# A change to a kernel

A Trainium2 kernel in raw Bass. Each change is traced through the code before it is run; then its result is given, and at the end why.

## The inputs

From the reference program:

~~~python
kernel_name = 'mk_early_fusion_embed_d1_tok_img768_r4_8785c7'
~~~

The reference program's inputs, by name, type and shape:

~~~text
x: float32 [64, 3, 224, 224]
x_txt: int32 [64, 77]
L0_tok_W: float32 [192, 768]
L0_tok_b: float32 [192]
L0_tok_class_token: float32 [192]
L0_tok_pos_emb: float32 [197, 192]
L0_txt_emb: float32 [8000, 192]
L0_txt_Wq: float32 [64, 192]
L0_txt_bq: float32 [192]
L0_txt_Wk: float32 [64, 192]
L0_txt_bk: float32 [192]
L0_txt_Wv: float32 [64, 192]
L0_txt_bv: float32 [192]
L0_txt_Wf: float32 [192, 192]
L0_txt_bf: float32 [192]
L0_txt_g1: float32 [192]
L0_txt_b1: float32 [192]
L0_txt_g2: float32 [192]
L0_txt_b2: float32 [192]
L0_attn_Wq: float32 [192, 256]
L0_attn_Wk: float32 [192, 256]
L0_attn_Wv: float32 [192, 256]
L0_attn_Wo: float32 [256, 192]
L0_attn_Wg: float32 [192, 192]
L0_ffn_ln_w: float32 [192]
L0_ffn_w_router: float32 [192, 16]
L0_ffn_wi: float32 [16, 192, 768]
L0_ffn_wo: float32 [16, 768, 192]
~~~

## The kernel

This version passes the check below. Parts that the changes do not touch are left out, as marked.

~~~python
from contextlib import ExitStack
import numpy as np
import concourse.bass as bass
from concourse import mybir
F32 = mybir.dt.float32
I32 = mybir.dt.int32
BF16 = mybir.dt.bfloat16
ALU = mybir.AluOpType
ACT = mybir.ActivationFunctionType
AX = mybir.AxisListType
ds = bass.ds
BATCH = 64
TXT = 77
IMG = 196
SEQ = 1 + IMG + TXT
D = 192
D0, D1 = 128, 64
# ... lines 18 to 20 left out
TH = 12
HD = D // TH
SLICE = D // 3
LAYERS = 2
HHALF = TH * TXT // 2
# ... lines 26 to 33 left out
NC_ = 3
PADT = C_OFF[2] + CH
KD = D // 96
AH, AD = 4, 64
DIM = AH * AD
AT0, AT1, AT2 = 0, SEQ, SEQ + (SEQ - C_OFF[1])
ATW = AT2 + C_LEN[2]
EXP = 16
# ... lines 42 to 50 left out
class Chain:
    def __init__(self, engine, sem):
        self.engine, self.sem, self.base, self.n = engine, sem, 0, 0
    def step(self, instruction):
        instruction.then_inc(self.sem, 1)
        self.n += 1
    def settle(self):
        self.engine.wait_ge(self.sem, self.base + self.n)
    def enter(self, offset):
        self.outer, self.base, self.n = (self.base + self.n, self.base + self.n + offset, 0)
        self.start = self.outer
    def leave(self, per_turn, turns):
        assert self.n == per_turn, self.n
        self.base, self.n = self.start + per_turn * turns, 0
class Scope:
    def __init__(self, nc, ctx, prefix):
        self.nc, self.ctx, self.prefix = nc, ctx, prefix
    def sb(self, name, shape, dt=F32):
        return self.ctx.enter_context(self.nc.sbuf_tensor(f"{self.prefix}_{name}", shape, dt))
    def ps(self, name, shape, dt=F32):
        return self.ctx.enter_context(self.nc.psum_tensor(f"{self.prefix}_{name}", shape, dt))
    def sem(self, name):
        return self.ctx.enter_context(self.nc.semaphore(f"{self.prefix}_{name}"))
def text_phase(nc, io, txt, ident, sems):
    with ExitStack() as ctx:
        S = Scope(nc, ctx, "t")
        S.sem = lambda name: sems.sem(f"t_{name}")
        h = S.sb("h", [128, 2, BATCH * TXT])
        ids = S.sb("ids", [TXT, BATCH], I32)
        ids_low = S.sb("ids_low", [TXT, BATCH])
        ids_wrapped = S.sb("ids_wrapped", [TXT, BATCH])
        ids_ok = S.sb("ids_ok", [TXT, BATCH], I32)
# ... lines 83 to 102 stand in the diff
        rstd = S.sb("rstd", [128, 2])
        minus_half = S.sb("minus_half", [128, 2])
        shift = S.sb("shift", [128, 2])
        aff1 = S.sb("aff1", [128, 2, 2])
        aff2 = S.sb("aff2", [128, 2, 2])
# ... lines 108 to 117 stand in the diff
        rows_turned, embedded, cleared = S.sem("rows_turned"), S.sem("embedded"), S.sem("cleared")
# ... lines 119 to 175 stand in the diff
            pool.wait_ge(const_ready, 1)
            pool.wait_ge(ids_ready, 1)
            with pool.Fori(0, BATCH // (2 * GATHERS)) as j:
                for par in range(2):
                    b = 2 * GATHERS * j + par * GATHERS
                    pool.wait_ge(rows_turned, b + GATHERS)
                    pool.tensor_copy(ids_now[:, par, :], ids_ok[:, ds(b, GATHERS)]).then_inc(ids_copied, 1)
                    pool.wait_ge(ids_copied, 2 * j + par + 1)
                    pool.sem_inc(passed_pool, 1)
                    for g in range(GATHERS):
                        pool.indirect_dma_start(
# ... lines 187 to 218 stand in the diff
                    pool.tensor_tensor(rstd[:], var_eps[:], minus_half[:], ALU.pow).then_inc(rstd_ready, 1)
# ... lines 220 to 255 stand in the diff
                    for par in range(2):
                        q = 2 * j + par
                        act.wait_ge(u_made, layer * FSTEPS + q + 1)
                        act.activation(tb[:, par, 0, :], h[:, 0, ds(q * FCOL, FCOL)], ACT.Identity,
                                       scale=aff1[:, 0, 0:1], bias=aff1[:, 1, 0:1])
                        act.activation(tb[0:D1, par, 1, :], h[0:D1, 1, ds(q * FCOL, FCOL)], ACT.Identity,
                                       scale=aff1[0:D1, 0, 1:2], bias=aff1[0:D1, 1, 1:2]).then_inc(t_ready, 1)
            act.wait_ge(aff2_ready, LAYERS + 1)
            with act.Fori(0, FSTEPS // 2) as j:
                for par in range(2):
                    q = 2 * j + par
                    act.wait_ge(y_stored, 4 * q + 4)
                    act.activation(tb[:, par, 0, :], h[:, 0, ds(q * FCOL, FCOL)], ACT.Identity,
                                   scale=aff2[:, 0, 0:1], bias=aff2[:, 1, 0:1])
                    act.activation(tb[0:D1, par, 1, :], h[0:D1, 1, ds(q * FCOL, FCOL)], ACT.Identity,
                                   scale=aff2[0:D1, 0, 1:2], bias=aff2[0:D1, 1, 1:2]).then_inc(y_ready, 1)
# ... lines 272 to 277 stand in the diff
                    pe.wait_ge(gathered[par], GATHERS * (16 * j + 16))
                    for g in range(GATHERS):
# ... lines 280 to 346 stand in the diff
                        lo, hi = tb[:, par, 0, :], tb[:, par, 1, :]
                        pe.matmul(ps_s[:, par, 0:FCOL], wf[:, 0, 0:D0], lo, start=True, stop=False)
                        pe.matmul(ps_s[:, par, 0:FCOL], wf[:, 1, 0:D0], hi, start=False, stop=True)
                        pe.matmul(ps_s[0:D1, 2 + par, 0:FCOL], wf[:, 0, D0:D], lo, start=True, stop=False)
                        pe.matmul(ps_s[0:D1, 2 + par, 0:FCOL], wf[:, 1, D0:D], hi, start=False, stop=True).then_inc(f_ready, 1)
            with pe.Fori(0, FSTEPS // 2) as j:
                for par in range(2):
                    pe.wait_ge(y_ready, 2 * j + par + 1)
                    for k in range(4):
                        t = slice(k * TXT, (k + 1) * TXT)
                        pe.wait_ge(y_stored, 8 * j + 4 * par + k + 7)
                        pe.transpose(ps_s[0:TXT, k % 2, 0:D0], tb[:, par, 0, t], ident[:])
                        pe.transpose(ps_s[0:TXT, k % 2, D0:D], tb[0:D1, par, 1, t], ident[0:D1, 0:D1]).then_inc(y_turned, 1)
# ... lines 360 to 370 stand in the diff
            ch.step(dve.tensor_scalar(ids_low[:], ids[:], 0.0, float(VOCAB), ALU.is_lt, ALU.mult))
            ch.settle()
# ... lines 373 to 378 stand in the diff
            ch.settle()
            with dve.Fori(0, BATCH // 2) as j:
                for par in range(2):
                    b = 2 * j + par
                    dve.wait_ge(rows_turned, b + 2 * GATHERS + 1)
                    dve.scalar_tensor_tensor(out=h[:, 0, cols(b)], in0=ps_s[:, par, 0:TXT], scalar=2.0,
                                             in1=pos[:, 0, :], op0=ALU.mult, op1=ALU.add)
                    dve.scalar_tensor_tensor(out=h[0:D1, 1, cols(b)], in0=ps_s[0:D1, par, TXT:2 * TXT], scalar=2.0,
# ... lines 387 to 427 stand in the diff
                ch.settle()
                dve.tensor_scalar(var_eps[:], mv[:, :, 1], BN_EPS, None, ALU.add).then_inc(var_ready, 1)
                dve.wait_ge(rstd_ready, n)
                ch.step(dve.tensor_tensor(aff[:, 0, :], vecs[:, which, :], rstd[:], ALU.mult))
                ch.settle()
# ... lines 433 to 455 stand in the diff
                        dve.wait_ge(f_ready, layer * FSTEPS + q + 1)
                        dve.scalar_tensor_tensor(out=h[:, 0, ds(q * FCOL, FCOL)], in0=ps_s[:, par, 0:FCOL], scalar=vecs[:, 0, 0:1],
                                                 in1=tb[:, par, 0, :], op0=ALU.add, op1=ALU.add)
                        dve.scalar_tensor_tensor(out=h[0:D1, 1, ds(q * FCOL, FCOL)], in0=ps_s[0:D1, 2 + par, 0:FCOL],
                                                 scalar=vecs[0:D1, 0, 1:2], in1=tb[0:D1, par, 1, :], op0=ALU.add,
                                                 op1=ALU.add).then_inc(u_made, 1)
# ... lines 462 to 473 stand in the diff
                    dve.wait_ge(y_turned, b + 1)
                    dve.tensor_copy(txt[:, ds(b, 1), :], ps_s[0:TXT, par, 0:D]).then_inc(y_stored, 1)
def carry(engine, sem):
    engine.sem_inc(sem, 1)
def fusion_phase(nc, io, out, txt, ident, rows_dram, table_dram, run, sems):
    with ExitStack() as ctx:
        S = Scope(nc, ctx, "f")
        S.sem = lambda name: sems.sem(f"f_{name}")
# ... lines 482 to 484 left out
        bias = S.sb("bias", [CH, 2, D])
        wq = S.sb("wq", [128, KD, DIM])
        wk = S.sb("wk", [128, KD, DIM])
        wv = S.sb("wv", [128, KD, DIM])
# ... lines 489 to 494 left out
        ones = S.sb("ones", [CH, CH], BF16)
# ... lines 496 to 510 left out
        qk = S.sb("qk", [128, 2, 4, PADT])
        va = S.sb("va", [128, 2, NC_, AH, AD + 1])
        th = S.sb("th", [CH, 2, NC_, D])
        at = S.sb("at", [128, AH, ATW])
# ... lines 515 to 525 left out
        first = S.sb("first", [CH, NC_])
# ... lines 527 to 530 left out
        slot = S.sb("slot", [CH, 2, NC_], I32)
        ob = S.sb("ob", [CH, 2, NC_, D])
        B = [S.ps(f"bank{n}", [128, 512]) for n in range(8)]
        loaded, made, filled = S.sem("loaded"), S.sem("made"), S.sem("filled")
# ... lines 535 to 537 left out
        (tok_done, h_ready, text_ready, var1, rstd1, ln1, xT_turned, xT_lo, xT_hi, qk_done, qk_read, fm,
         vg_done, vg_ready, at_done, masked, num_done, o_ready, oT_turned, oT_ready, oT_high, y_done, h2_ready,
         var2, rstd2, rms_ready, l_ready, normed, base_ready, nT_turned, nT_ready, lg_done, ex_in, ex_ready,
         rp_ready, hot_ready, cum_done, slots_ready, ob_ready, pool_chain, chain, passed_dve, passed_pool) = (S.sem(n) for n in (
# ... lines 542 to 546 left out
        LOADS = 12
        MADE = 14
        def turns(engine, turn):
            for i in range(8):
                turn(i, i % 4, True, i >= 1, i >= 2, i >= 3, i >= 4)
            with engine.Fori(0, BATCH // 4 - 3) as j:
                for k in range(4):
                    turn(4 * j + 8 + k, k, True, True, True, True, True)
            for i in range(BATCH - 4, BATCH + 4):
                turn(i, i % 4, i < BATCH, i - 1 < BATCH, i - 2 < BATCH, i - 3 < BATCH, True)
        passed_sp = S.sem("passed_sp")
# ... lines 558 to 560 left out
        def _(sp):
            sp.dma_start(wt[:], io["w_tok"]).then_inc(loaded, 16)
            sp.dma_start(posb[:], io["pos_emb"]).then_inc(loaded, 16)
            sp.dma_start(bias[:], io["tok_bias"]).then_inc(loaded, 16)
            for t, n in ((wq, "a_wq"), (wk, "a_wk"), (wv, "a_wv"), (wg, "a_wg")):
                sp.dma_start(t[:], io[n]).then_inc(loaded, 16)
            sp.dma_start(wo[:], io["a_wo"].rearrange("(k p) n -> p k n", p=128)).then_inc(loaded, 16)
            sp.dma_start(wr[:], io["w_router"]).then_inc(loaded, 16)
            sp.dma_start(lnw[:], io["ln_w"].partition_broadcast(CH)).then_inc(loaded, 16)
            sp.dma_start(mask[:], io["mask"]).then_inc(loaded, 16)
            sp.dma_start(rank[:], io["rank"]).then_inc(loaded, 16)
            sp.wait_ge(made, MADE)
            sp.dma_start(table_dram.rearrange("(p n) o -> p (n o)", p=128), pad_ids[:]).then_inc(filled, 16)
            def load_patches(b, p2):
                sp.wait_ge(tok_done, b + 1)
                carry(sp, passed_sp)
                sp.dma_start(xk[:, p2, :, :].rearrange("p k t -> p (k t)"),
                             io["patches"][ds(b, 1), :, :].rearrange("b p n -> (b p) n")).then_inc(xk_in[p2], 16)
# ... lines 579 to 601 left out
        def _(pool):
# ... lines 603 to 615 left out
            def turn(i, p4, a, b1, b2, c, d):
                p2 = p4 % 2
                if c:
                    pool.wait_ge(var2, i - 2)
                    pool.tensor_tensor(rs2[:], ve2[:], minus_half[:], ALU.pow).then_inc(rstd2, 1)
                    pool.wait_ge(rstd2, i - 2)
                    ch.step(pool.tensor_tensor(ms1[:], mv2[:, :, 1], rs2[:], ALU.mult))
                    ch.settle()
                    ch.step(pool.tensor_tensor(ms2[:], ms1[:], rs2[:], ALU.mult))
                    ch.settle()
                    carry(pool, passed_pool)
                    ch.step(pool.tensor_scalar(ms3[:], ms2[:], 1e-6, None, ALU.add))
                    ch.settle()
                    pool.tensor_tensor(rms[:], ms3[:], minus_half[:], ALU.pow).then_inc(rms_ready, 1)
                if a:
                    pool.wait_ge(var1, i + 1)
                    pool.tensor_tensor(rs1[:], ve1[:], minus_half[:], ALU.pow).then_inc(rstd1, 1)
                if c:
                    q = 1 - p2
                    pool.wait_ge(normed, i - 2)
                    pool.tensor_tensor(rt[:, q, :, D:2 * D], h[:, (p4 + 1) % 4, :, :], ln2[:], ALU.add).then_inc(base_ready, 1)
                if d:
                    pool.wait_ge(slots_ready, i - 2)
                    carry(pool, passed_pool)
                    for n in range(NC_):
                        rows = slice(0, C_LEN[n])
                        pool.indirect_dma_start(
                            out=table_dram, out_offset=bass.IndirectOffsetOnAxis(ap=slot[rows, p2, n:n + 1], axis=0),
                            in_=tid_i[rows, p2, n:n + 1], in_offset=None,
                            bounds_check=EXP * REGION - 1, oob_is_err=False).then_inc(slots_out[p2], 16)
                if c:
                    q = 1 - p2
                    pool.wait_ge(rp_ready, i - 2)
                    carry(pool, passed_pool)
                    for n in range(NC_):
                        mm = pool.tensor_scalar(ob[:, q, n, :], rt[:, q, n, 0:D], rt[:, q, n, 2 * D:2 * D + 1], None, ALU.mult)
                    ch.step(mm)
                    ch.settle()
                    pool.tensor_tensor(ob[:, q, :, :], ob[:, q, :, :], rt[:, q, :, D:2 * D], ALU.add).then_inc(ob_ready, 1)
# ... lines 655 to 657 left out
            done = ch.n
# ... lines 659 to 669 left out
        def _(act):
            act.wait_ge(made, MADE)
            def turn(i, p4, a, b1, b2, c, d):
                p2 = p4 % 2
                if a:
                    if not isinstance(i, int) or i >= 4:
                        act.wait_ge(l_ready, i - 3)
                        act.wait_ge(base_ready, i - 3)
                    act.activation(h[0:TXT, p4, 2, :], txt[:, ds(i, 1), :].rearrange("p b n -> p (b n)"), ACT.Copy).then_inc(text_ready, 1)
                if b1:
                    q = 1 - p2
                    for n in range(4):
                        act.wait_ge(qk_done, 4 * (i - 1) + n + 1)
                        act.wait_ge(fm, 4 * (i - 1) + n + 1)
                        act.activation(e_sb[:, n, :], B[3 + n][:, 0:SEQ], ACT.Exp)
                        act.activation(r_sb[:, n, :], B[3 + n][:, 0:SEQ], ACT.Relu).then_inc(qk_read, 1)
                if c:
                    act.wait_ge(nT_turned, i - 2)
                    act.activation(nT[0:96, 0, 0:SEQ], B[1][0:96, 0:SEQ], ACT.Copy)
                    act.activation(nT[0:96, 1, 0:SEQ], B[2][0:96, 0:SEQ], ACT.Copy).then_inc(nT_ready, 1)
                if b1:
                    act.wait_ge(vg_done, 4 * (i - 1) + 1)
                    act.activation(va[0:CH, q, 0:2, :, 0:AD], B[3][0:CH, :].rearrange("p (c h e) -> p c h e", c=2, h=AH), ACT.Copy).then_inc(vg_ready, 1)
                    act.wait_ge(vg_done, 4 * (i - 1) + 2)
                    act.activation(va[0:CH, q, 2, :, 0:AD], B[4][0:CH, 0:DIM].rearrange("p (h e) -> p h e", h=AH), ACT.Copy).then_inc(vg_ready, 1)
                    act.wait_ge(vg_done, 4 * (i - 1) + 3)
                    act.activation(th[:, q, 0:2, :], B[5][0:CH, 0:2 * D].rearrange("p (c n) -> p c n", c=2), ACT.Tanh, scale=0.5).then_inc(vg_ready, 1)
                    act.wait_ge(vg_done, 4 * (i - 1) + 4)
                    act.activation(th[:, q, 2, :], B[6][0:CH, 0:D], ACT.Tanh, scale=0.5).then_inc(vg_ready, 1)
                if a:
                    act.wait_ge(xT_turned, i + 1)
                    act.activation(xT[0:96, p2, 0, 0:SEQ], B[1][0:96, 0:SEQ], ACT.Copy).then_inc(xT_lo, 1)
                if b2:
                    act.wait_ge(oT_turned, i - 1)
                    act.activation(oT[:, 0, 0:SEQ], B[1][:, 0:SEQ], ACT.Copy).then_inc(oT_ready, 1)
                if c:
                    act.wait_ge(ex_in, i - 2)
                    act.activation(ex[:], less[:], ACT.Exp).then_inc(ex_ready, 1)
            turns(act, turn)
        @block.tensor
        def _(pe):
# ... lines 711 to 723 left out
            def turned(source):
# ... lines 725 to 859 left out
        def _(dve):
# ... lines 861 to 874 left out
            def turn(i, p4, a, b1, b2, c, d):
# ... lines 876 to 983 left out
                if c:
                    lg = B[7][0:CH, 0:NC_ * EXP].rearrange("p (c e) -> p c e", c=NC_)
                    wide = [CH, NC_, EXP]
# ... lines 987 to 1013 left out
            done = ch.n
# ... lines 1015 to 1023 left out
def moe_phase(nc, io, out, ident, rows_dram, table_dram, run, sems):
    with ExitStack() as ctx:
        S = Scope(nc, ctx, "m")
        S.sem = lambda name: sems.sem(f"m_{name}")
# ... lines 1028 to 1056 left out
        loaded, small, made, tiles_ready = S.sem("loaded"), S.sem("small"), S.sem("made"), S.sem("tiles_ready")
# ... lines 1058 to 1061 left out
        (x_turned, xa_ready, xr_ready, up_done, hT_lo, hT_hi, y_done, finished, chain, passed_sp, passed_pool) = (S.sem(n) for n in (
            "x_turned", "xa_ready", "xr_ready", "up_done", "hT_lo", "hT_hi", "y_done", "finished", "chain", "passed_sp", "passed_pool"))
# ... lines 1064 to 1210 left out
        def _(dve):
# ... lines 1212 to 1243 left out
            dve.sem_inc(tiles_ready, 1)
# ... lines 1245 to 1249 left out
            def x_copy(t):
                dve.wait_ge(x_turned, t + 1)
                dve.tensor_copy(xr[0:D1, :], ps_x[1][0:D1, 0:TILE])
                dve.tensor_copy(xr[D1:128, :], ps_x[1][0:D1, 0:TILE]).then_inc(xr_ready, 1)
            def finish(t, p, before):
# ... lines 1255 to 1257 left out
                dve.scalar_tensor_tensor(out=ob[:, p, :], in0=ps_y[:, 0:D], scalar=g[:, p, 2 * D:2 * D + 1], in1=g[:, p, D:2 * D],
                                         op0=ALU.mult, op1=ALU.add).then_inc(finished, 1)
# ... lines 1260 to 1277 left out
def build(nc, io, out):
    with ExitStack() as ctx:
        S = Scope(nc, ctx, "g")
        rows_dram = nc.dram_tensor("token_rows", [BATCH * SEQ, ROW], F32, kind="Internal").ap()
        table_dram = nc.dram_tensor("expert_table", [TABLE, 1], I32, kind="Internal").ap()
        ident = S.sb("ident", [128, 128])
        run = S.sb("run", [CH, EXP])
        made = S.sem("made")
        with nc.Block() as block:
            @block.gpsimd
            def _(pool):
                pool.memset(ident[:], 0.0).then_inc(made, 1)
# ... lines 1290 to 1298 left out
def layout(inputs):
# ... lines 1300 to 1306 left out
    pe[:, ::2] = np.sin(p / 2500 ** (2 * i / D)).T
    pe[:, 1::2] = np.cos(p / 2500 ** (2 * i / D)).T
    pos = np.zeros((128, 2, TXT), f)
# ... lines 1310 to 1320 stand in the diff
    r["Wf"][:, 0], r["Wf"][0:D1, 1] = a["L0_txt_Wf"][0:D0], a["L0_txt_Wf"][D0:D]
    vecs = np.zeros((128, 5, 2), f)
    for n, name in enumerate(("bf", "g1", "b1", "g2", "b2")):
# ... lines 1324 to 1330 stand in the diff
    patches[:, :, :, 1:1 + IMG] = x.transpose(0, 2, 1, 3)
    r["patches"] = patches.reshape(BATCH, 128, KP * 2 * CH)
    r["w_tok"] = a["L0_tok_W"].T.reshape(KP, 128, D).transpose(1, 0, 2)
# ... lines 1334 to 1336 left out
    tb = np.zeros((2 * CH, D), f)
    tb[0] = a["L0_tok_class_token"]
# ... lines 1339 to 1356 left out
def kernel(**inputs):
# ... lines 1358 to 1361 left out
    io = {k: nc.dram_tensor(f"in_{k}", v.shape, mybir.dt.from_np(v.dtype), kind="ExternalInput").ap()
# ... lines 1363 to 1367 left out
~~~

## The check

Each version is built for the chip and then run in the instruction-level simulator with its race detector on. The run must end, and the outputs must be finite and agree with the reference within bounds. A version can fail by a data race, a semaphore race, a deadlock, NaN or inf, wrong values, a read of memory that it has not written, or a refusal by the build. The simulator fills memory that was never written with NaN and refuses most reads of bytes that still belong to an earlier tile. The race detector takes semaphore waits and drains, with what follows from them, as order. Queue order serves between TensorE's matmuls and transposes, except in the row-tile case below; on another engine it does not order a compute instruction's write after an earlier compute instruction's read, whatever the distance. It also counts as data races, when nothing orders them, two engines on one PSUM bank and 32-partition quadrant, reads included; two matmuls from different row tiles of one tiling mode into one bank and quadrant; and two Pool instructions in which different Q7 cores both read or both write the same 16 partitions, the cores being counted from each operand's start partition. A wait on an engine's compute instruction covers its earlier compute instructions. Most reads of SBUF or PSUM bytes last written under another tensor's name are refused, padding included.

## Change 1, to the kernel above

~~~diff
--- before.py
+++ after.py
@@ -83,20 +83,22 @@
         ids_now = S.sb("ids_now", [TXT, 2, GATHERS], I32)
         rows = S.sb("rows", [TXT, 2, GATHERS, D])
         pos = S.sb("pos", [128, 2, TXT])
-        wqk = S.sb("wqk", [128, 2, 3, 128])
+        wqk = S.sb("wqk", [128, 3, 128])
+        qk_bias = S.sb("qk_bias", [128, 2, 3])
         wv = S.sb("wv", [128, D])
         wf = S.sb("wf", [128, 2, D])
         vecs = S.sb("vecs", [128, 5, 2])
-        hs = S.sb("hs", [128, 2, 3, 2 * TXT])
-        q_all = S.sb("q_all", [128, 3, 2 * TXT])
-        q_sb = S.sb("q", [128, 4, 2, 3, 2 * TXT])
+        hqk = S.sb("hqk", [128, 2, 2 * TXT])
+        hv = S.sb("hv", [128, 2, 2 * TXT])
+        q_sb = S.sb("q", [128, 2, 3, 2 * TXT])
         k_sb = S.sb("k", [128, 2, 3, 2 * TXT])
         v_sb = S.sb("v", [128, 4, 2 * D])
-        top = S.sb("top", [TXT, 4, 3])
-        rsum = S.sb("rsum", [TXT, 2, 4, 3])
-        rinv = S.sb("rinv", [TXT, 2, 4, 3])
-        probs = S.sb("probs", [128, 2, 4, 3, TXT])
-        pt = S.sb("pt", [128, TH, TXT])
+        one_cols = S.sb("one_cols", [128, 2, 32])
+        top = S.sb("top", [TXT, 2, 4, 3])
+        lowered = S.sb("lowered", [TXT, 2, 4, 3, TXT])
+        pt = S.sb("pt", [TXT, 2, TH, TXT])
+        inv = S.sb("inv", [128, 2 * TXT])
+        o_sb = S.sb("o", [128, 2, 2, TXT])
         stats = S.sb("stats", [128, 2, BATCH, 6])
         mv = S.sb("mv", [128, 2, 2])
         var_eps = S.sb("var_eps", [128, 2])
@@ -108,10 +110,11 @@
         tb = S.sb("tb", [128, 2, 2, FCOL])
         ps_s = S.ps("scores", [128, 4, 512])
         ps_pt = S.ps("probsT", [128, 2, 512])
-        ps_qk = S.ps("qk", [128, 512])
-        ps_o = S.ps("mixed", [128, 512])
-        v_ps = ps_s[0:TXT, 3, 3 * TXT:3 * TXT + D]
-        o_ps = ps_o[:, 0:2 * TXT].rearrange("p (c t) -> p c t", c=2)
+        ps_q = S.ps("q", [128, 512])
+        ps_k = S.ps("k", [128, 512])
+        SC = 3 * TXT
+        o_ps = ps_k[:, 0:2 * TXT]
+        d_ps = ps_k[:, 2 * TXT:4 * TXT]
         loaded, const_ready = S.sem("loaded"), S.sem("const_ready")
         ids_ready, ids_copied = S.sem("ids_ready"), S.sem("ids_copied")
         gathered = [S.sem("gathered0"), S.sem("gathered1")]
@@ -119,57 +122,42 @@
         aff1_ready, aff2_ready = S.sem("aff1_ready"), S.sem("aff2_ready")
         var_ready, rstd_ready = S.sem("var_ready"), S.sem("rstd_ready")
         base_low, base_high = S.sem("base_low"), S.sem("base_high")
-        staged, projected, k_made = S.sem("staged"), S.sem("projected"), S.sem("k_made")
-        q_made, q_in = S.sem("q_made"), [S.sem("q_in0"), S.sem("q_in1")]
-        v_projected, v_read = S.sem("v_projected"), S.sem("v_read")
-        inverted, keys_staged = S.sem("inverted"), S.sem("keys_staged")
-        scored, topped, exp_done, normed = S.sem("scored"), S.sem("topped"), S.sem("exp_done"), S.sem("normed")
-        turned, pt_ready, mixed, added, z_ready = (S.sem("turned"), S.sem("pt_ready"), S.sem("mixed"), S.sem("added"),
-                                                   S.sem("z_ready"))
+        staged, projected, q_made, k_made = S.sem("staged"), S.sem("projected"), S.sem("q_made"), S.sem("k_made")
+        v_projected, v_made = S.sem("v_projected"), S.sem("v_made")
+        scored, topped, lower_done, turned, exp_done = (S.sem("scored"), S.sem("topped"), S.sem("lower_done"), S.sem("turned"),
+                                                        S.sem("exp_done"))
+        mixed, inverted, divided, added, z_ready = (S.sem("mixed"), S.sem("inverted"), S.sem("divided"), S.sem("added"),
+                                                    S.sem("z_ready"))
         t_ready, f_ready, u_made, u_ready = S.sem("t_ready"), S.sem("f_ready"), S.sem("u_made"), S.sem("u_ready")
         y_ready, y_turned, y_stored = S.sem("y_ready"), S.sem("y_turned"), S.sem("y_stored")
         dve_chain, passed_dve, passed_pool = S.sem("dve_chain"), S.sem("passed_dve"), S.sem("passed_pool")
-        passed_sp = S.sem("passed_sp")
-        def cols(b):
-            return ds(b * TXT, TXT)
+        PAIRS = BATCH // 2
+        def cols(b, n=1):
+            return ds(b * TXT, n * TXT)
         def turns(engine, layer, turn):
-            n0, pair0, quad0 = layer * BATCH, layer * PAIRS, layer * (BATCH // 4)
+            n0, pair0 = layer * BATCH, layer * PAIRS
             for b in range(4):
-                turn(n0 + b, b, pair0 + b // 2, quad0 + b // 4, b)
+                turn(b, n0 + b, pair0 + b // 2, b)
             with engine.Fori(0, BATCH // 4 - 2) as j:
                 for k in range(4):
-                    turn(n0 + 4 * j + 4 + k, 4 * j + 4 + k, pair0 + 2 * j + 2 + k // 2, quad0 + j + 1, k)
-            for b in range(BATCH - 4, BATCH):
-                turn(n0 + b, b, pair0 + b // 2, quad0 + b // 4, b % 4)
-        def within(b, ahead):
-            return not isinstance(b, int) or b + ahead < BATCH
-        PAIRS = BATCH // 2
+                    turn(4 * j + 4 + k, 4 * j + (n0 + 4 + k), 2 * j + (pair0 + 2 + k // 2), k)
+            for b in range(BATCH - 4, BATCH + 3):
+                turn(b, n0 + b, pair0 + b // 2, b % 4)
+        def has(b, ahead):
+            return not isinstance(b, int) or 0 <= b + ahead < BATCH
         block = ctx.enter_context(nc.Block())
-        LOADS = 8
+        LOADS = 9
         @block.sync
         def _(sp):
             sp.dma_start(ids[:], io["ids"]).then_inc(loaded, 16)
             sp.dma_start(pos[:], io["pos"]).then_inc(loaded, 16)
             sp.dma_start(wqk[:], io["wqk"]).then_inc(loaded, 16)
+            sp.dma_start(qk_bias[:], io["qk_bias"]).then_inc(loaded, 16)
             sp.dma_start(wv[:], io["wv"]).then_inc(loaded, 16)
             sp.dma_start(wf[:], io["Wf"]).then_inc(loaded, 16)
             sp.dma_start(vecs[:], io["vecs"]).then_inc(loaded, 16)
-            sp.wait_ge(cleared, 6)
             for par in range(2):
-                sp.dma_start(hs[SLICE:SLICE + 1, par, :, :], io["ones"]).then_inc(loaded, 16)
-            def spread(pair, par):
-                sp.wait_ge(q_made, pair + 1)
-                carry(sp, passed_sp)
-                for r in range(4):
-                    g = slice(32 * r, 32 * r + 32)
-                    sp.dma_start(q_sb[g, r, par, :, :].rearrange("p c t -> p (c t)"),
-                                 q_all[g, :, :].rearrange("p c t -> p (c t)")).then_inc(q_in[par], 16)
-            def turn(n, b, pair, quad, p4):
-                if p4 % 2 == 0 and within(b, 2):
-                    spread(pair + 1, (p4 // 2 + 1) % 2)
-            with sp.Fori(0, LAYERS) as layer:
-                spread(layer * PAIRS, 0)
-                turns(sp, layer, turn)
+                sp.dma_start(hv[SLICE:SLICE + 1, par, :], io["ones"]).then_inc(loaded, 16)
         @block.gpsimd
         def _(pool):
             pool.memset(minus_half[:], -0.5).then_inc(const_ready, 1)
@@ -187,32 +175,27 @@
                             out=rows[:, par, g, :], out_offset=None, in_=io["emb"],
                             in_offset=bass.IndirectOffsetOnAxis(ap=ids_now[:, par, g:g + 1], axis=0),
                         ).then_inc(gathered[par], 16)
-            def stage(pair, first_batch, par):
-                c = ds(first_batch * TXT, 2 * TXT)
-                pool.tensor_copy(hs[0:SLICE, par, 1, :], h[SLICE:D0, 0, c]).then_inc(keys_staged, 1)
-                pool.wait_ge(keys_staged, pair + 1)
-                carry(pool, passed_pool)
-                pool.tensor_copy(hs[0:SLICE, par, 0, :], h[0:SLICE, 0, c])
-                pool.tensor_copy(hs[0:SLICE, par, 2, :], h[0:D1, 1, c]).then_inc(staged, 1)
-            def turn(n, b, pair, quad, p4):
-                if p4 % 2 and within(b, 4):
+            def stage(b, par):
+                pool.tensor_copy(hqk[:, par, :], h[:, 0, cols(b, 2)])
+                pool.tensor_copy(hv[0:SLICE, par, :], h[0:D1, 1, cols(b, 2)]).then_inc(staged, 1)
+            def turn(b, n, pair, k):
+                if k % 2 == 1 and has(b, 3):
+                    pool.wait_ge(projected, pair + 1)
                     pool.wait_ge(v_projected, n + 1)
-                    pool.wait_ge(normed, 4 * n)
                     carry(pool, passed_pool)
-                    stage(pair + 2, b + 3, p4 // 2)
-                for r in range(4):
-                    pool.wait_ge(inverted, 4 * n + r + 1)
-                    pool.tensor_tensor(probs[0:TXT, p4 % 2, r, :, :], probs[0:TXT, p4 % 2, r, :, :],
-                                       rinv[:, p4 % 2, r, :].unsqueeze(2).to_broadcast([TXT, 3, TXT]),
-                                       ALU.mult).then_inc(normed, 1)
-            with pool.Fori(0, LAYERS) as layer:
+                    stage(b + 3, k // 2)
+                if has(b, -2):
+                    pool.wait_ge(divided, n - 1)
+                    carry(pool, passed_pool)
+                    c = cols(b - 2)
+                    pool.tensor_tensor(h[:, 0, c], h[:, 0, c], o_sb[:, k % 2, 0, :], ALU.add)
+                    pool.tensor_tensor(h[0:D1, 1, c], h[0:D1, 1, c], o_sb[0:D1, k % 2, 1, :], ALU.add).then_inc(added, 1)
+            for layer in range(LAYERS):
                 pool.wait_ge(base_low, layer + 1)
                 pool.wait_ge(base_high, layer + 1)
                 carry(pool, passed_pool)
-                stage(layer * PAIRS, 0, 0)
-                pool.wait_ge(staged, layer * PAIRS + 1)
-                carry(pool, passed_pool)
-                stage(layer * PAIRS + 1, 2, 1)
+                stage(0, 0)
+                stage(2, 1)
                 turns(pool, layer, turn)
                 for k in range(2):
                     pool.wait_ge(var_ready, 2 * layer + k + 1)
@@ -220,36 +203,45 @@
         @block.scalar
         def _(act):
             act.wait_ge(loaded, 16 * LOADS)
-            def turn(n, b, pair, quad, p4):
-                par = p4 % 2
-                for r in range(4):
-                    if r == 2 and within(b, 2):
-                        if par:
-                            k_relu(pair + 1, (p4 // 2 + 1) % 2)
-                        else:
-                            act.wait_ge(q_in[p4 // 2], 64 * quad + 64)
-                            q_relu(pair + 1)
-                    act.wait_ge(topped, 4 * n + r + 1)
-                    for c in range(3):
-                        e = act.activation(probs[0:TXT, par, r, c, :], ps_s[0:TXT, r, c * TXT:(c + 1) * TXT], ACT.Exp,
-                                           bias=top[:, r, c:c + 1], accum_out=rsum[:, par, r, c:c + 1])
-                    e.then_inc(exp_done, 1)
-            def q_relu(pair):
-                act.wait_ge(projected, 2 * pair + 1)
-                q = ps_qk[:, 0:6 * TXT].rearrange("p (c t) -> p c t", c=3)
-                act.activation(q_all[:], q, ACT.Relu, scale=float(D) ** -0.5).then_inc(q_made, 1)
+            act.wait_ge(cleared, 3)
+            def q_relu(pair, par):
+                act.wait_ge(projected, pair + 1)
+                for c in range(3):
+                    a = act.activation(q_sb[:, par, c, :], ps_q[:, 2 * c * TXT:2 * (c + 1) * TXT], ACT.Relu,
+                                       bias=qk_bias[:, 0, c:c + 1], scale=float(D) ** -0.5)
+                a.then_inc(q_made, 1)
             def k_relu(pair, par):
-                act.wait_ge(projected, 2 * pair + 2)
-                act.activation(k_sb[:, par, :, :], ps_qk[:, 0:6 * TXT].rearrange("p (c t) -> p c t", c=3),
-                               ACT.Relu).then_inc(k_made, 1)
-            act.wait_ge(cleared, 6)
-            with act.Fori(0, LAYERS) as layer:
+                for c in range(3):
+                    a = act.activation(k_sb[:, par, c, :], ps_k[:, 2 * c * TXT:2 * (c + 1) * TXT], ACT.Relu,
+                                       bias=qk_bias[:, 1, c:c + 1])
+                a.then_inc(k_made, 1)
+            def v_relu(n, slot):
+                act.wait_ge(v_projected, n + 2)
+                for i in range(2):
+                    v4 = ps_q[0:TXT, i * D:(i + 1) * D].rearrange("p (g two d) -> p g two d", two=2, d=HD)
+                    to = v_sb[0:TXT, slot + i, :].rearrange("p (g q d) -> p g q d", q=4, d=HD)[:, :, 0:4:3, :]
+                    act.activation(to, v4, ACT.Relu).then_inc(v_made, 1)
+            def exp(n, par):
+                act.wait_ge(turned, n + 1)
+                act.activation(pt[:, par, :, :].rearrange("p (f g) t -> p f (g t)", f=2), ps_pt[0:TXT, :, 0:2 * SC],
+                               ACT.Exp).then_inc(exp_done, 1)
+            def turn(b, n, pair, k):
+                if k % 2 == 0 and has(b, 2):
+                    k_relu(pair + 1, 1 - k // 2)
+                if has(b, -1):
+                    exp(n - 1, (k + 1) % 2)
+                if k % 2 == 0 and has(b, 2):
+                    q_relu(pair + 1, 1 - k // 2)
+                if k % 2 == 1 and has(b, 1):
+                    v_relu(n + 1, (k + 1) % 4)
+            for layer in range(LAYERS):
                 n0, pair0 = layer * BATCH, layer * PAIRS
                 act.wait_ge(aff2_ready, layer + 1)
                 act.activation(h[:, 0, :], h[:, 0, :], ACT.Identity, scale=aff2[:, 0, 0:1],
                                bias=aff2[:, 1, 0:1]).then_inc(base_low, 1)
-                q_relu(pair0)
+                q_relu(pair0, 0)
                 k_relu(pair0, 0)
+                v_relu(n0, 0)
                 turns(act, layer, turn)
                 act.wait_ge(aff1_ready, layer + 1)
                 with act.Fori(0, FSTEPS // 2) as j:
@@ -272,6 +264,7 @@
         @block.tensor
         def _(pe):
             pe.wait_ge(loaded, 16 * LOADS)
+            pe.wait_ge(cleared, 3)
             pe.sem_inc(rows_turned, 2 * GATHERS)
             with pe.Fori(0, BATCH // (2 * GATHERS)) as j:
                 for par in range(2):
@@ -280,67 +273,87 @@
                         pe.wait_ge(embedded, 2 * GATHERS * j + par * GATHERS + g + 1)
                         pe.transpose(ps_s[:, g % 2, 0:TXT], rows[:, par, g, 0:D0], ident[0:TXT, 0:TXT])
                         pe.transpose(ps_s[0:D1, g % 2, TXT:2 * TXT], rows[:, par, g, D0:D], ident[0:TXT, 0:TXT]).then_inc(rows_turned, 1)
-            def project(pair, par, which):
+            def project(pair, par):
                 pe.wait_ge(staged, pair + 1)
                 for c in range(3):
-                    mm = pe.matmul(ps_qk[:, 2 * c * TXT:2 * (c + 1) * TXT], wqk[:, which, c, :], hs[:, par, which, :],
-                                   start=True, stop=True)
+                    t = slice(2 * c * TXT, 2 * (c + 1) * TXT)
+                    pe.matmul(ps_q[:, t], wqk[0:SLICE, c, :], hqk[0:SLICE, par, :], start=True, stop=True)
+                    mm = pe.matmul(ps_k[:, t], wqk[SLICE:128, c, :], hqk[SLICE:128, par, :], start=True, stop=True)
                 mm.then_inc(projected, 1)
-            def project_v(par, k):
-                pe.matmul(v_ps, hs[:, par, 2, k * TXT:(k + 1) * TXT], wv[:], start=True, stop=True).then_inc(v_projected, 1)
-            def scores(n, p4, r):
-                t = slice((p4 % 2) * TXT, (p4 % 2 + 1) * TXT)
+            def project_v(par):
+                for i in range(2):
+                    pe.matmul(ps_q[0:TXT, i * D:(i + 1) * D], hv[0:SLICE + 1, par, i * TXT:(i + 1) * TXT], wv[0:SLICE + 1, :],
+                              start=True, stop=True).then_inc(v_projected, 1)
+            def scores(k):
+                t = slice((k % 2) * TXT, (k % 2 + 1) * TXT)
                 for c in range(3):
-                    mm = pe.matmul(ps_s[0:TXT, r, c * TXT:(c + 1) * TXT], q_sb[:, r, p4 // 2, c, t], k_sb[:, p4 // 2, c, t],
-                                   start=True, stop=True)
+                    for r in range(4):
+                        g = slice(32 * r, 32 * r + 32)
+                        mm = pe.matmul(ps_s[0:TXT, r, c * TXT:(c + 1) * TXT], q_sb[g, k // 2, c, t], k_sb[g, k // 2, c, t],
+                                       start=True, stop=True)
                 mm.then_inc(scored, 1)
-            def turn_probs(n, p4):
-                for r in range(4):
-                    pe.wait_ge(normed, 4 * n + r + 1)
-                    for c in range(3):
-                        hh = 3 * (r % 2) + c
-                        mm = pe.transpose(ps_pt[0:TXT, r // 2, hh * TXT:(hh + 1) * TXT], probs[0:TXT, p4 % 2, r, c, :], ident[0:TXT, 0:TXT])
-                    if r % 2:
-                        mm.then_inc(turned, 1)
-            def mix(n, p4):
-                pe.wait_ge(added, n + 1)
-                for half in range(2):
-                    pe.wait_ge(pt_ready, 2 * n + half + 1)
-                    for c in range(3):
-                        g = 2 * c + half
-                        for k in range(2):
-                            mm = pe.matmul(o_ps[32 * (g % 4):32 * (g % 4) + 32, g // 4, :],
-                                           v_sb[:, p4, 32 * (2 * g + k):32 * (2 * g + k) + 32],
-                                           pt[:, 6 * half + 3 * k + c, :], start=(k == 0), stop=(k == 1))
+            def turn_scores(par):
+                for c in range(3):
+                    for r in range(4):
+                        head = 4 * c + r
+                        mm = pe.transpose(ps_pt[0:TXT, head // 6, (head % 6) * TXT:(head % 6 + 1) * TXT], lowered[:, par, r, c, :],
+                                          ident[0:TXT, 0:TXT])
+                mm.then_inc(turned, 1)
+            def mix(k):
+                par = k % 2
+                for i in range(2):
+                    for g in range(4):
+                        at = slice(32 * g, 32 * g + 32)
+                        pe.matmul(o_ps[at, 0:TXT], v_sb[0:TXT, k, 32 * (2 * g + i):32 * (2 * g + i) + 32], pt[:, par, 2 * g + i, :],
+                                  start=(i == 0), stop=(i == 1))
+                for i in range(2):
+                    for g in range(4):
+                        at = slice(32 * g, 32 * g + 32)
+                        pe.matmul(d_ps[at, 0:TXT], one_cols[0:TXT, i, :], pt[:, par, 2 * g + i, :], start=(i == 0), stop=(i == 1))
+                for i in range(2):
+                    for g in (4, 5):
+                        at = slice(32 * (g - 2), 32 * (g - 2) + 32)
+                        pe.matmul(o_ps[at, TXT:2 * TXT], v_sb[0:TXT, k, 32 * (2 * g + i):32 * (2 * g + i) + 32], pt[:, par, 2 * g + i, :],
+                                  start=(i == 0), stop=(i == 1))
+                for i in range(2):
+                    for g in (4, 5):
+                        at = slice(32 * (g - 2), 32 * (g - 2) + 32)
+                        mm = pe.matmul(d_ps[at, TXT:2 * TXT], one_cols[0:TXT, i, :], pt[:, par, 2 * g + i, :], start=(i == 0), stop=(i == 1))
                 mm.then_inc(mixed, 1)
-            def turn(n, b, pair, quad, p4):
-                pe.wait_ge(q_in[p4 // 2], 64 * quad + 64)
-                pe.wait_ge(k_made, pair + 1)
-                for r in range(3):
-                    pe.wait_ge(exp_done, 4 * n + r + 1)
-                    scores(n, p4, r)
-                pe.wait_ge(exp_done, 4 * n + 4)
-                pe.wait_ge(v_read, n + 1)
-                if within(b, 1):
-                    project_v(((p4 + 1) // 2) % 2, (p4 + 1) % 2)
-                scores(n, p4, 3)
-                if within(b, 2):
-                    if p4 % 2:
-                        pe.wait_ge(q_made, pair + 2)
-                    project(pair + 1, (p4 // 2 + 1) % 2, p4 % 2)
-                if p4 or not isinstance(b, int) or b:
-                    turn_probs(n - 1, (p4 + 3) % 4)
-                if p4 or not isinstance(b, int) or b:
-                    mix(n - 1, (p4 + 3) % 4)
-            with pe.Fori(0, LAYERS) as layer:
-                n0, pair0 = layer * BATCH, layer * PAIRS
-                project(pair0, 0, 0)
-                pe.wait_ge(q_made, pair0 + 1)
-                project(pair0, 0, 1)
-                project_v(0, 0)
+            def turn(b, n, pair, k):
+                if has(b, 0):
+                    if k % 2 == 0:
+                        pe.wait_ge(q_made, pair + 1)
+                        pe.wait_ge(k_made, pair + 1)
+                    if has(b, -1):
+                        pe.wait_ge(lower_done, n)
+                    scores(k)
+                if k % 2 == 0 and has(b, 2):
+                    pe.wait_ge(v_made, 2 * pair + 2)
+                    if has(b, -3):
+                        pe.wait_ge(divided, n - 2)
+                    project(pair + 1, 1 - k // 2)
+                if has(b, -1):
+                    if not has(b, 0):
+                        pe.wait_ge(lower_done, n)
+                    if has(b, -2):
+                        pe.wait_ge(exp_done, n - 1)
+                    turn_scores((k + 1) % 2)
+                if has(b, -2):
+                    pe.wait_ge(exp_done, n - 1)
+                    if has(b, -3):
+                        pe.wait_ge(divided, n - 2)
+                    if k % 2 == 0 and has(b, 2):
+                        pe.wait_ge(k_made, pair + 2)
+                    mix((k + 2) % 4)
+                if k % 2 == 1 and has(b, 1):
+                    pe.wait_ge(q_made, pair + 2)
+                    project_v(1 - k // 2)
+            for layer in range(LAYERS):
+                project(layer * PAIRS, 0)
+                pe.wait_ge(q_made, layer * PAIRS + 1)
+                project_v(0)
                 turns(pe, layer, turn)
-                turn_probs(n0 + BATCH - 1, 3)
-                mix(n0 + BATCH - 1, 3)
                 with pe.Fori(0, FSTEPS // 2) as j:
                     for par in range(2):
                         pe.wait_ge(t_ready, layer * FSTEPS + 2 * j + par + 1)
@@ -360,11 +373,13 @@
         @block.vector
         def _(dve):
             ch = Chain(dve, dve_chain)
-            for t in (hs, v_sb, probs, pt, q_sb, tb):
-                dve.memset(t[:], 0.0).then_inc(cleared, 1)
+            ch.step(dve.memset(one_cols[:], 0.0))
+            dve.memset(v_sb[:], 0.0).then_inc(cleared, 1)
+            dve.memset(tb[:], 0.0).then_inc(cleared, 1)
+            ch.settle()
+            dve.memset(one_cols[:, 0, 0:HD], 1.0)
+            dve.memset(one_cols[:, 1, HD:2 * HD], 1.0).then_inc(cleared, 1)
             dve.sem_inc(embedded, 2)
-            dve.sem_inc(added, 1)
-            dve.sem_inc(exp_done, 4)
             dve.sem_inc(u_made, 2)
             dve.sem_inc(y_stored, 8)
             dve.wait_ge(loaded, 16 * LOADS)
@@ -373,6 +388,7 @@
             ch.step(dve.tensor_tensor(ids_wrapped[:], ids[:], ids_low[:], ALU.add))
             ch.settle()
             dve.tensor_scalar(ids_ok[:], ids_wrapped[:], 0.0, float(VOCAB - 1), ALU.max, ALU.min).then_inc(ids_ready, 1)
+            dve.tensor_scalar(qk_bias[:, 0, :], qk_bias[:, 0, :], float(D) ** -0.5, None, ALU.mult)
             dve.memset(aff2[:, 0, :], 1.0)
             ch.step(dve.memset(aff2[:, 1, :], 0.0))
             ch.step(dve.memset(mv[:], 1.0))
@@ -387,41 +403,35 @@
                                              in1=pos[0:D1, 1, :], op0=ALU.mult, op1=ALU.add).then_inc(embedded, 1)
             dve.wait_ge(embedded, BATCH + 2)
             dve.sem_inc(aff2_ready, 1)
-            def v_relu(n, par):
-                v4 = v_ps.rearrange("p (g two d) -> p g two d", two=2, d=HD)
-                to = v_sb[0:TXT, par, :].rearrange("p (g w) -> p g w", w=4 * HD)
-                dve.wait_ge(v_projected, n + 1)
-                dve.tensor_scalar(to[:, :, 0:HD], v4[:, :, 0, :], 0.0, None, ALU.max)
-                dve.tensor_scalar(to[:, :, 3 * HD:4 * HD], v4[:, :, 1, :], 0.0, None, ALU.max).then_inc(v_read, 1)
-            def turn(n, b, pair, quad, p4):
-                for r in range(4):
-                    dve.wait_ge(scored, 4 * n + r + 1)
-                    if r == 2 and not (isinstance(b, int) and b < 2):
-                        add_mixed(n - 2, b - 2)
-                    if r == 3 and within(b, 1):
-                        v_relu(n + 1, (p4 + 1) % 4)
-                    dve.tensor_reduce(out=top[:, r, :], in_=ps_s[0:TXT, r, 0:3 * TXT].rearrange("p (c t) -> p c t", c=3),
-                                      axis=AX.X, op=ALU.max, negate=True).then_inc(topped, 1)
-                if p4 or not isinstance(b, int) or b:
-                    copy_probs(n - 1)
-                invert(n, p4 % 2, 0)
-                invert(n, p4 % 2, 2)
-            def invert(n, par, first):
-                for r in range(first, first + 2):
-                    dve.wait_ge(exp_done, 4 * n + r + 5)
-                    dve.reciprocal(rinv[:, par, r, :], rsum[:, par, r, :]).then_inc(inverted, 1)
-            def copy_probs(n):
-                for half in range(2):
-                    dve.wait_ge(turned, 2 * n + half + 1)
-                    dve.tensor_copy(pt[0:TXT, 6 * half:6 * half + 6, :],
-                                    ps_pt[0:TXT, half, 0:HHALF].rearrange("p (h t) -> p h t", h=TH // 2)).then_inc(pt_ready, 1)
-            def add_mixed(n, b):
+            wide = [TXT, 4, 3, TXT]
+            def lower(n, par):
+                s = ps_s[0:TXT, :, 0:SC].rearrange("p r (c t) -> p r c t", c=3)
+                dve.wait_ge(scored, n + 1)
+                dve.tensor_reduce(out=top[:, par, :, :], in_=s, axis=AX.X, op=ALU.max).then_inc(topped, 1)
+                dve.wait_ge(topped, n + 1)
+                dve.tensor_tensor(lowered[:, par, :, :, :], s, top[:, par, :, :].unsqueeze(3).to_broadcast(wide),
+                                  ALU.subtract).then_inc(lower_done, 1)
+            def divide(n, par, used):
                 dve.wait_ge(mixed, n + 1)
-                dve.tensor_tensor(h[:, 0, cols(b)], h[:, 0, cols(b)], o_ps[:, 0, :], ALU.add)
-                dve.tensor_tensor(h[0:D1, 1, cols(b)], h[0:D1, 1, cols(b)], o_ps[0:D1, 1, :], ALU.add).then_inc(added, 1)
-                dve.wait_ge(added, n + 2)
+                dve.reciprocal(inv[:, 0:TXT], d_ps[:, 0:TXT])
+                dve.reciprocal(inv[D1:128, TXT:2 * TXT], d_ps[D1:128, TXT:2 * TXT]).then_inc(inverted, 1)
+                dve.wait_ge(inverted, n + 1)
+                if used is not None:
+                    dve.wait_ge(added, used)
+                dve.tensor_tensor(o_sb[:, par, 0, :], o_ps[:, 0:TXT], inv[:, 0:TXT], ALU.mult)
+                dve.tensor_tensor(o_sb[0:D1, par, 1, :], o_ps[D1:128, TXT:2 * TXT], inv[D1:128, TXT:2 * TXT],
+                                  ALU.mult).then_inc(divided, 1)
+            def measure(b, n):
+                dve.wait_ge(added, n + 1)
                 dve.bn_stats(out=stats[:, 0, ds(b, 1), :], in_=h[:, 0, cols(b)])
                 dve.bn_stats(out=stats[0:D1, 1, ds(b, 1), :], in_=h[0:D1, 1, cols(b)]).then_inc(z_ready, 1)
+            def turn(b, n, pair, k):
+                if has(b, 0):
+                    lower(n, k % 2)
+                if has(b, -2):
+                    divide(n - 2, k % 2, n - 3 if has(b, -4) else None)
+                if has(b, -3):
+                    measure(b - 3, n - 3)
             def affine(aff, count, which, n, ready):
                 dve.bn_aggr(out=mv[:, 0, :], in_=stats[:, 0, 0:count, :].rearrange("p n s -> p (n s)"))
                 ch.step(dve.bn_aggr(out=mv[0:D1, 1, :], in_=stats[0:D1, 1, 0:count, :].rearrange("p n s -> p (n s)")))
@@ -433,23 +443,14 @@
                 ch.step(dve.tensor_tensor(shift[:], mv[:, :, 0], aff[:, 0, :], ALU.mult))
                 ch.settle()
                 dve.tensor_tensor(aff[:, 1, :], vecs[:, which + 1, :], shift[:], ALU.subtract).then_inc(ready, 1)
-            LAYER_CHAIN = 6
-            with dve.Fori(0, LAYERS) as layer:
-                ch.enter(layer * LAYER_CHAIN)
-                start, base = ch.start, ch.base
-                n0 = layer * BATCH
+            for layer in range(LAYERS):
                 dve.wait_ge(aff2_ready, layer + 1)
                 dve.tensor_scalar(h[0:D1, 1, :], h[0:D1, 1, :], aff2[0:D1, 0, 1:2], aff2[0:D1, 1, 1:2],
                                   ALU.mult, ALU.add).then_inc(base_high, 1)
-                v_relu(n0, 0)
                 turns(dve, layer, turn)
-                add_mixed(n0 + BATCH - 2, BATCH - 2)
-                copy_probs(n0 + BATCH - 1)
-                add_mixed(n0 + BATCH - 1, BATCH - 1)
-                dve.wait_ge(z_ready, n0 + BATCH)
+                dve.wait_ge(z_ready, (layer + 1) * BATCH)
                 dve.sem_inc(passed_dve, 1)
                 affine(aff1, BATCH, 1, 2 * layer + 1, aff1_ready)
-                done = ch.n
                 with dve.Fori(0, FSTEPS // 2) as j:
                     for par in range(2):
                         q = 2 * j + par
@@ -462,12 +463,9 @@
                         dve.wait_ge(u_made, layer * FSTEPS + q + 3)
                         dve.bn_stats(out=stats[:, 0, ds(q, 1), :], in_=h[:, 0, ds(q * FCOL, FCOL)])
                         dve.bn_stats(out=stats[0:D1, 1, ds(q, 1), :], in_=h[0:D1, 1, ds(q * FCOL, FCOL)]).then_inc(u_ready, 1)
-                ch.base, ch.n = base, done
                 dve.wait_ge(u_ready, (layer + 1) * FSTEPS)
                 dve.sem_inc(passed_dve, 1)
                 affine(aff2, FSTEPS, 3, 2 * layer + 2, aff2_ready)
-                assert ch.n == LAYER_CHAIN, ch.n
-                ch.start = start
             with dve.Fori(0, BATCH // 2) as j:
                 for par in range(2):
                     b = 2 * j + par
@@ -1310,11 +1308,13 @@
     pos[:, 0] = pe.T[0:D0]
     pos[0:D1, 1] = pe.T[D0:D]
     r["pos"] = pos
-    wqk = np.zeros((128, 2, 3, 4, 32), f)
+    wqk = np.zeros((2, SLICE, 3, 4, 32), f)
+    qk_bias = np.zeros((4, 32, 2, 3), f)
     for s, n in enumerate("qk"):
-        wqk[0:SLICE, s, :, :, 0:HD] = a[f"L0_txt_W{n}"].reshape(SLICE, 3, 4, HD)
-        wqk[SLICE, s, :, :, 0:HD] = a[f"L0_txt_b{n}"].reshape(3, 4, HD)
-    r["wqk"] = wqk.reshape(128, 2, 3, 128)
+        wqk[s, :, :, :, 0:HD] = a[f"L0_txt_W{n}"].reshape(SLICE, 3, 4, HD)
+        qk_bias[:, 0:HD, s, :] = a[f"L0_txt_b{n}"].reshape(3, 4, HD).transpose(1, 2, 0)
+    r["wqk"] = wqk.reshape(128, 3, 128)
+    r["qk_bias"] = qk_bias.reshape(128, 2, 3)
     r["wv"] = np.zeros((128, D), f)
     r["wv"][0:SLICE], r["wv"][SLICE] = a["L0_txt_Wv"], a["L0_txt_bv"]
     r["Wf"] = np.zeros((128, 2, D), f)
@@ -1324,7 +1324,7 @@
         vecs[:, n, 0] = a[f"L0_txt_{name}"][0:D0]
         vecs[0:D1, n, 1] = a[f"L0_txt_{name}"][D0:D]
     r["vecs"] = vecs
-    r["ones"] = np.ones((1, 3, 2 * TXT), f)
+    r["ones"] = np.ones((1, 2 * TXT), f)
     G, P = 14, 16
     x = a["x"].reshape(BATCH, 3, G, P, G, P).transpose(0, 1, 3, 5, 2, 4).reshape(BATCH, KP, 128, IMG)
     patches = np.zeros((BATCH, 128, KP, 2 * CH), f)
~~~

### Trace

1. Hunks in order.
 - Buffers: `wqk` loses its q/k axis; `qk_bias`, `hqk`, `hv`, `one_cols`, `lowered`, `inv`, `o_sb` appear; `q_sb`, `pt`, `top` change shape.
 - PSUM: `ps_s` 4 banks, `ps_pt` 2, `ps_q` 1, `ps_k` 1; `o_ps` and `d_ps` are views of `ps_k`.
 - Semaphores: new `lower_done`, `v_made`, `divided`; `q_in`, `normed`, `v_read`, `pt_ready` go. `turns` runs b from 0 to 66, with `has` as the guard. `LOADS` is 9.
 - SP: the spread of q is removed. Pool: `stage` and the add into `h`. ACT: `q_relu`, `k_relu`, `v_relu`, `exp`. PE: new project, scores, transposes, mix. DVE: `lower`, `divide`, `measure`, layers unrolled. Host layout follows.

2. Sizes and loads. Banks: 4 + 2 + 1 + 1 = 8, which fits. Loads: ids, pos, wqk, qk_bias, wv, Wf, vecs, then two of ones, 9 in all, equal to `LOADS`. `cleared` gets one each from v_sb, tb and the last one_cols memset: 3, which ACT and PE await. The one_cols zeroing is settled before the ones go in.

3. Is everything read also written? `hv` is read as `hv[0:SLICE + 1, ...]`: rows 0 to 63 from `stage`, row 64 from the ones DMA. `hqk` gets all 128 rows. `pt` is now 77 rows and read as 77. `wqk` has 128 columns per chunk with zeros in padding, so `ps_q` and `ps_k` are filled on all 128 partitions. `inv[D1:128, TXT:2 * TXT]` is written before it is read, with `inverted` awaited between. Nothing unwritten is found here.

4. Do row tiles share a bank? In `project`, rows 0 to 63 write `ps_q` and rows 64 to 127 write `ps_k`: two banks. In `scores`, row group r writes `ps_s[0:TXT, r, ...]`, so each row tile keeps its own bank. The `mix` matmuls start at partition 0 with 77 rows and differ only in column tile. The Trainium skill's PSUM page lets different column tiles use one bank.

5. Do the accumulation groups in `ps_k` disturb each other? For quadrant g, o at columns 0:77 runs start then stop before d at 154:231 starts. A start clears bits over bank and quadrant but not data (PSUM page), and the o group is already closed. Groups 4 and 5 follow in quadrants 2 and 3 by the same scheme. Arithmetic: v heads sit in blocks 0 and 3 of each 64 columns, so i=0 and i=1 give rows 0-15 and 16-31; one_cols matches. Sound.

6. PE's reuse of banks, with real turns. Turn b=4, n=4 (layer 0): `scores` waits `lower_done` 4, so batch 3 is lowered. `project(pair + 1, ...)`, with pair 2, waits `v_made` 6, so batches 4 and 5 have left `ps_q`, and `divided` 2, so batch 1's o and d have left `ps_k`. Then `turn_scores` waits `exp_done` 3, and `mix` of batch 2 waits `k_made` 4, intended to mean that pair 3's keys have left `ps_k`. That meaning depends on when ACT issues `k_relu`, which comes next.

7. ACT's side of `ps_k`. What makes `k_relu(pair + 1, ...)` come after `project(pair + 1, ...)`? `q_relu` begins with
 `act.wait_ge(projected, pair + 1)`.
 `k_relu` has no wait at all: its first line is the loop over `act.activation(k_sb[:, par, c, :], ps_k[...]`. The old one had `act.wait_ge(projected, 2 * pair + 2)`. At layer start the calls are `q_relu(pair0, 0)` then `k_relu(pair0, 0)`, so the earlier wait covers that first use. In `turn`, however, the order is `k_relu`, then `exp`, then `q_relu`.

8. Run by hand, layer 0. ACT: `q_relu(0,0)` waits projected 1; `k_relu(0,0)`; `v_relu(0,0)` waits `v_projected` 1+1 = 2, and increments `v_made` to 2. Turn b=0, k=0: `has(0, 2)` holds, so `k_relu(1, 1)` issues at once. `has(0,-1)` is false, so there is no `exp` either.
 PE: `project(0,0)` (projected 1), wait `q_made` 1, `project_v(0)` (v_projected 2), turn 0: `scores(0)`, wait `v_made` 2, then `project(1, 1)` writing `ps_k` and raising projected to 2.
 ACT's strongest knowledge of PE when it reads `ps_k` is v_projected 2, which precedes `project(1,1)`. So nothing orders that write before ACT's read. In the other direction, PE waits `v_made` 2, from instructions issued before `k_relu(1,1)`, so the write is not held behind the read either. The two touch all of `ps_k`'s 462 columns on two engines, unordered: a data race, and also two engines on one bank and quadrant.

9. Could another wait supply the order in later trips? Turn b=2: just before it ACT ran `v_relu(2, 2)` in turn 1, waiting v_projected 4, which PE raises at the end of its turn 1. PE's `project(2,0)` is in turn 2, after that. So `k_relu(2, 0)` is again unordered. Middle trip b=6 repeats it: turn 5's `v_relu` waits v_projected 8, issued at the end of PE's turn 5, and `project(4, ...)` lies in turn 6. The last is b=60, `k_relu(31, ...)`, alike. Every in-turn call is exposed.
 The consequence reaches further: `k_made` climbs early, so PE's `pe.wait_ge(k_made, pair + 2)` before `mix` no longer says that the new keys were read.

10. Remaining places. `exp` of n-1 writes pt slot (b-1)%2, last read by mix of b-3 in PE's turn b-1, issued before the `turned` awaited. `lowered` slots are covered by `scored`, raised after transposes of b-2. Pool's `stage` waits `projected` and `v_projected`. In `divide`, `used` = n-3 covers o_sb's earlier occupant, batch b-4. `v_sb` slots 0 and 1 are rewritten for batches 4, 5 after v_projected 6, behind mix of batch 1. All of these hold.

11. Does a build fault come earlier? `S.sb("q", ...)` and `S.ps("q", ...)` both form the name "t_q", and "k" likewise. Whether the builder objects across SBUF and PSUM is not shown, and the Trainium skill does not say, so this stays only a doubt. Every operand seen has at most three free dims, with one PSUM input on each Vector instruction.

12. Weighing. The unordered read of `ps_k` by `k_relu` exists on every schedule from turn 0. No wait was found circular: the early `k_made` only releases PE sooner. Stale keys would also give wrong numbers, but the race detector should meet the access first. The forecast is a data race on `ps_k` between PE's `project` and ACT's `k_relu`.

Verdict before the run: it fails with a data race (chance of passing: 3 in 100).

### Result

The version was refused by the build.

~~~text
ValueError: Tensor name 't_q' already used (TensorDebugInfo(tensor_name='t_q', format='NHCW', shape=VecI64([128, 2, 3, 154])))
  line 1365, in kernel: build(nc, io, out)
  line 1294, in build: text_phase(nc, io, txt, ident, S)
  line 113, in text_phase: ps_q = S.ps("q", [128, 512])
  line 71, in ps: return self.ctx.enter_context(self.nc.psum_tensor(f"{self.prefix}_{name}", shape, dt))
~~~

## Trying a fix

Step 11 raised this as a doubt: `S.sb("q", ...)` with shape 128, 2, 3, 154 holds `t_q`, so line 113's `S.ps("q", ...)` is refused. `t_k` would follow. Both PSUM names must change. Steps 7 to 9 found the next fault, `k_relu` without its `projected` wait; it is cured too.

~~~diff
--- before.py
+++ after.py
@@ -111,6 +111,6 @@
         ps_s = S.ps("scores", [128, 4, 512])
         ps_pt = S.ps("probsT", [128, 2, 512])
-        ps_q = S.ps("q", [128, 512])
-        ps_k = S.ps("k", [128, 512])
+        ps_q = S.ps("q_ps", [128, 512])
+        ps_k = S.ps("k_ps", [128, 512])
         SC = 3 * TXT
         o_ps = ps_k[:, 0:2 * TXT]
@@ -212,4 +212,5 @@
                 a.then_inc(q_made, 1)
             def k_relu(pair, par):
+                act.wait_ge(projected, pair + 1)
                 for c in range(3):
                     a = act.activation(k_sb[:, par, c, :], ps_k[:, 2 * c * TXT:2 * (c + 1) * TXT], ACT.Relu,
~~~

The names `t_q_ps` and `t_k_ps` match no printed tensor. The added wait orders every `k_relu` after its `project`, and makes `k_made` guard `mix` as intended. It closes no cycle: `project` in a turn needs only `v_made` and `divided` from earlier turns, and `exp` comes after it. Remaining risk lies in build limits that the name error hid, such as the matmul operands starting at partition 96 in `scores`. Chance of passing: 77 in 100.

The patched version passed the check.

The run confirms that the patched version builds and passes; it was not run on a chip. The patch cures the fault for the check and gives up nothing the change set out to do. No run tested the wait in `k_relu` alone, so its need is unproven by runs. The forecast's "needs only `v_made` and `divided`" is false: `project` opens with `pe.wait_ge(staged, pair + 1)`, and the turn's `scores` before it awaits `lower_done`. "Both PSUM names must change" is too strict: one name of each pair has to change, and new names for the two SBUF tensors would part the pairs as well.

## Why change 1 failed

One name, passed as here to `nc.sbuf_tensor` or `nc.psum_tensor`, serves one tensor, whichever memory it lies in. The rule comes from the message, since the first holder lies in SBUF and the refused one in PSUM.

The wait added to `k_relu` is apart from the message. The old `k_relu` had `act.wait_ge(projected, 2 * pair + 2)`; no run shows the race its loss opened.

On a chip. The build refuses this version, so no program exists and nothing reaches a chip.

The trace in hindsight. Step 11 went wrong in its weighing. It found the deciding pair of names, then set it aside as "only a doubt", and step 12 ranked a race first. A refusal precedes any run, so the doubt had to be weighed against the race rather than dropped. The printed code gave a hint: the version before the change named its PSUM tensors "scores", "probsT", "qk" and "mixed", none of them the string passed to a printed `S.sb` call of `text_phase`, and both helpers build names by one formula.

Steps 7 to 9 describe an actual gap: `k_relu` has no wait on `projected`, and the patched version adds one. The race itself was not run, because the refusal came first. Step 8 is right for the first turn, and its count of 462 columns is right (6 * 77).

To carry over. When a change adds tensors through helpers that build a name from a prefix and a short string, write out the full names across SBUF and PSUM and look for repeats before ranking any run-time fault, since a build refusal comes first.
